# A change to a kernel

A Trainium2 kernel in Tile for eight cores. Each change is traced through the code before it is run; then its result is given, and at the end why.

## The inputs

From the reference program:

~~~python
kernel_name = 'mk_conv_preact_d4_conv_nchw2048_r4_1588b6'
~~~

The reference program's inputs, by name, type and shape, before any split over the cores:

~~~text
x: bfloat16 [4, 512, 16, 32]
L0_conv_gate_w: bfloat16 [8, 512]
L0_conv_w1: bfloat16 [8, 1024, 512]
L0_conv_w2: bfloat16 [8, 512, 1024]
L0_conv_w3: bfloat16 [8, 1024, 512]
L1_conv_w3: bfloat16 [512, 1, 3]
L1_conv_w7: bfloat16 [512, 1, 7]
L1_conv_w15: bfloat16 [512, 1, 15]
L1_conv_w_mix: bfloat16 [32, 96]
L2_conv_w3: bfloat16 [512, 1, 3]
L2_conv_w7: bfloat16 [512, 1, 7]
L2_conv_w15: bfloat16 [512, 1, 15]
L2_conv_w_mix: bfloat16 [32, 96]
L3_conv_w3: bfloat16 [512, 1, 3]
L3_conv_w7: bfloat16 [512, 1, 7]
L3_conv_w15: bfloat16 [512, 1, 15]
L3_conv_w_mix: bfloat16 [32, 96]
~~~

## The kernel

This version passes the check below.

~~~python
import contextlib
import numpy as np
import concourse.bass as bass
from concourse import mybir
from concourse.libnrt import PhysicalAddress, get_dma_mask_from_physical, logical_to_physical_core_id
BF = mybir.dt.bfloat16
F32 = mybir.dt.float32
I32 = mybir.dt.int32
U32 = mybir.dt.uint32
ALU = mybir.AluOpType
ACT = mybir.ActivationFunctionType
AX = mybir.AxisListType
GROUPS = [list(range(8))]
NT = 2048
D = 512
F = 1024
W = 96
TL = 32
CAP = 640
LEAD = 128
HP = LEAD + CAP
TAPS = (3, 7, 15)
JB = (2, 3, 5)
JU = (6, 10, 18)
J4 = (8, 12, 20)
NN = 76
NH = 12
NTOK = 304
NWARM = 4
NW1 = 4
def input_shard_spec():
    return {}
def _consts():
    p = np.arange(128)
    cb = np.zeros((128, 512), np.float32)
    cb[:, 0:128] = np.eye(128)
    cb[:, 128:256] = (p[:, None] > p[None, :])
    cb[:, 256:384] = 1.0
    cb[:, 384:512] = p[None, :]
    cf = np.zeros((128, 193), np.float32)
    cf[80:, 136] = 1.0
    cf[:, 0:128] = (p[:, None] // 16 == p[None, :] // 16) / 16.0
    cf[:, 128:136] = np.arange(8)[None]
    cf[:, 137:193] = -(np.arange(8)[None, :] > np.arange(7)[:, None]).astype(np.float32).reshape(1, 56)
    return cb, cf
def kernel(tc, ins, outs, dbg=None):
    nc = tc.nc
    V, S, PE, GP, SY = nc.vector, nc.scalar, nc.tensor, nc.gpsimd, nc.sync
    xin = ins["x"][:, :, :, :].rearrange("b t h d -> (b t) (h d)")
    cbn, cfn = _consts()
    import ml_dtypes
    btab = nc.inline_tensor(cbn.astype(ml_dtypes.bfloat16), name="btab")
    ftab = nc.inline_tensor(cfn, name="ftab")
    import ml_dtypes
    hm = np.zeros((8, 128, NN), np.float32)
    hm[0::2, :, 0:NH] = 1e28
    htab = nc.inline_tensor(hm.reshape(8, 128 * NN).astype(ml_dtypes.bfloat16), name="htab")
    with contextlib.ExitStack() as es:
        cp = es.enter_context(tc.sbuf_pool(name="cp", bufs=1))
        wk = es.enter_context(tc.sbuf_pool(name="wk", bufs=2))
        ps = es.enter_context(tc.psum_pool(name="ps", bufs=2))
        pid_s = SY.partition_id()
        pid_v = V.partition_id()
        ET = mybir.EngineType
        es.enter_context(tc.manual_schedule(engines={ET.PE, ET.Activation, ET.DVE, ET.Pool, ET.SP}))
        def evac(eng, out, in_):
            (S.copy if eng == "S" else V.tensor_copy)(out=out, in_=in_)
        x_own = cp.tile([128, 3, D], BF, name="x_own")
        SY.dma_start(x_own[:, 1:3, :], xin[bass.ds(pid_s * 256, 256), :].rearrange("(b p) d -> p b d", p=128))
        perm = cp.tile([128, 128], BF, name="perm")
        cb = cp.tile([128, 512], BF, name="cb")
        S.dma_start(cb[:], btab[:, :])
        cf = cp.tile([128, 193], F32, name="cf")
        S.dma_start(cf[:], ftab[:, :])
        gate = cp.tile([8, D], BF, name="gate")
        SY.dma_start(gate[:], ins["L0_conv_gate_w"][:, :])
        ident, tri, ones, iot = (cb[:, 128 * i:128 * i + 128] for i in range(4))
        gsum = cf[:, 0:128]
        iota8 = cf[:, 128:136]
        junk = cp.tile([128, 512], BF, name="junk")
        V.memset(junk[:], 0.0)
        xc = [cp.tile([128, HP], BF, name=f"xc{c}", tag=("Sel", "xd", "sq", "T12")[c]) for c in range(4)]
        for c in range(4):
            V.memset(xc[c][:].bitcast(F32), 0.0)
        mhalf = cp.tile([128, 4], F32, name="mhalf")
        V.memset(mhalf[:], -0.5)
        mine = cp.tile([128, 8], F32, name="mine")
        V.memset(mine[:], 0.0)
        V.memset(mine[:, bass.ds(pid_v, 1)], 1.0)
        onesn = cp.tile([128, 128], BF, name="onesn")
        GP.memset(onesn[:], 1.0 / 8192.0)
        epst = cp.tile([128, 1], F32, name="epst")
        GP.memset(epst[:], 1e-5)
        actw = wk.tile([128, 1], F32, name="actw")
        S.activation(out=actw[:], in_=mhalf[:, 0:1], func=ACT.Silu)
        w1r = cp.tile([128, 8, D], BF, name="w1r", tag="rawA")
        w32r = cp.tile([128, 2, 4096], BF, name="w32r", tag="rawBC")
        w3r = w32r[:, 0].rearrange("p (b d) -> p b d", b=8)
        w2r = w32r[:, 1].rearrange("p (b f) -> p b f", b=4)
        for w_, nm in ((w1r[:], "L0_conv_w1"), (w3r, "L0_conv_w3")):
            for h in range(2):
                SY.dma_start(w_[:, 4 * h:4 * h + 4, :], ins[nm][bass.ds(pid_s, 1), 512 * h:512 * h + 512, :].rearrange("o (b p) d -> p (o b) d", p=128))
        SY.dma_start(x_own[:, 0, :], xin[bass.ds((pid_s * 256 + (NT - 128)) % NT, 128), :])
        wmix = cp.tile([32, 3, 96], BF, name="wmix")
        traw = cp.tile([128, 3, 100], BF, name="traw")
        ROFF = (0, 12, 40)
        SOFF = (0, 24, 64)
        for l in range(3):
            SY.dma_start(wmix[:, l, :], ins[f"L{l+1}_conv_w_mix"][:, :])
            for s, k in enumerate(TAPS):
                SY.dma_start(traw[:, l, ROFF[s]:ROFF[s] + 4 * k].rearrange("p (h k) -> p h k", k=k), ins[f"L{l+1}_conv_w{k}"][:, :, :].rearrange("(h p) o k -> p h (o k)", p=128))
        def late_loads():
            SY.dma_start(hold[:], xs[1][0:1, 1, 7, :])
            SY.dma_start(w2r, ins["L0_conv_w2"][bass.ds(pid_s, 1), :, :].rearrange("o (b p) f -> p (o b) f", p=128))
            SY.dma_start(hbig[:], htab[bass.ds(pid_s, 1), :].rearrange("o (p f) -> (o p) f", p=128))
        hold = cp.tile([1, W], BF, name="hold")
        hbig = cp.tile([128, NN], BF, name="hbig")
        xs = [cp.tile([128, 2, 8, W], BF, name=f"xs{z}", tag=f"xs{z}") for z in range(2)]
        xr = [cp.tile([128, 2, 8, W], BF, name=f"xr{z}", tag=f"xr{z}") for z in range(2)]
        cnts = cp.tile([128, 8], BF, name="cnts")
        cnta = cp.tile([128, 8, 8], BF, name="cnta")
        ccx = tc.collective(replica_groups=GROUPS, shared_outs=[xr[0][:], xr[1][:], cnta[:]], sems=5)
        cc = ccx.__enter__()
        RP = cp.tile([128, 4, 3, 136], BF, name="RP")
        GP.memset(RP[:], 0.0)
        Ts = {}
        TAGS = {(1, 0): "w3T", (1, 1): "w2T", (2, 0): "xs0", (2, 1): "w1T", (2, 2): "rawBC"}
        def t_alloc(l, s, eng=GP):
            T = Ts[l, s] = cp.tile([128, 16, J4[s], 32], BF, name=f"T{l}{s}", tag=TAGS.get((l, s), f"T{l}{s}"))
            eng.memset(T[:, :, 0:2, :], 0.0)
        def warm(n, w=512):
            wup = ps.tile([128, 512], F32, name="wup", tag="Y")
            for _ in range(n):
                PE.matmul(wup[:, 0:w], lhsT=junk[:, 0:128], rhs=junk[:, 0:w], start=True, stop=True)
        for a in range(4):
            V.tensor_copy(out=perm[:, 32 * a:32 * a + 32], in_=cb[:, 32 * (3 - a):32 * (3 - a) + 32])
        warm(8)
        t_alloc(0, 2)
        gT = cp.tile([128, 4, 8], BF, name="gT")
        sg = cp.tile([128, 8], F32, name="sg")
        mrn = cp.tile([128, 3, 3], F32, name="mrn")
        Mk = cp.tile([128, 3, 8], BF, name="Mk")
        Wg = cp.tile([128, 3, 8], F32, name="Wg")
        def gating(bs, first):
            n = len(bs)
            sl_ = slice(bs[0], bs[0] + n)
            def t(name, shape, dt=F32):
                return wk.tile([128, n] + shape, dt, name=f"{name}{n}", bufs=1)
            xtp = ps.tile([128, 8, 128], BF, name="xtp", tag="Y")
            for i, b in enumerate(bs):
                for c in range(4):
                    PE.transpose(xtp[:, i * 4 + c, :], x_own[:, b, 128 * c:128 * c + 128], ident)
            xT = wk.tile([128, 8, 128], BF, name="xT", bufs=1)
            me = t("me", [2])
            if first:
                gtp = ps.tile([128, 4, 8], BF, name="gtp", tag="sm")
                for c in range(4):
                    PE.transpose(gtp[:, c, :], gate[:, 128 * c:128 * c + 128], ident[0:8, 0:8])
                scr = wk.tile([128, D], BF, name="scr", bufs=1)
                S.activation(out=scr[:], in_=x_own[:, 2, :], func=ACT.Copy, scale=1.0 / D, accum_out=me[:, 1, 0:1])
                S.activation(out=scr[:], in_=x_own[:, 2, :], func=ACT.Square, scale=D ** -0.5, accum_out=me[:, 1, 1:2])
            for i in range(n):
                S.copy(out=xT[:, 4 * i:4 * i + 4, :], in_=xtp[:, 4 * i:4 * i + 4, :])
            st6 = t("st6", [6])
            mv = t("mv", [2])
            V.bn_stats(out=st6[:, 0, :], in_=x_own[:, bs[0], :])
            V.bn_aggr(out=mv[:, 0, :], in_=st6[:, 0, :])
            V.tensor_copy(out=me[:, 0:1, 0], in_=mv[:, 0:1, 0])
            V.tensor_tensor(out=me[:, 0:1, 1], in0=mv[:, 0:1, 0], in1=mv[:, 0:1, 0], op=ALU.mult)
            V.tensor_tensor(out=me[:, 0:1, 1], in0=me[:, 0:1, 1], in1=mv[:, 0:1, 1], op=ALU.add)
            if first:
                V.tensor_copy(out=gT[:], in_=gtp[:])
            yield
            gps = ps.tile([128, 2 * n], F32, name="gps", tag="sm")
            PE.matmul(gps[:], lhsT=gsum, rhs=me[:].rearrange("p b k -> p (b k)"), start=True, stop=True)
            gm = t("gm", [2])
            V.tensor_copy(out=gm[:].rearrange("p b k -> p (b k)"), in_=gps[:])
            var = t("var", [])
            V.tensor_tensor(out=var[:], in0=gm[:, :, 0], in1=gm[:, :, 0], op=ALU.mult)
            V.tensor_scalar(out=mrn[:, sl_, 0], in0=gm[:, :, 0], scalar1=-1.0, scalar2=None, op0=ALU.mult)
            V.scalar_tensor_tensor(out=var[:], in0=gm[:, :, 1], scalar=1e-5, in1=var[:], op0=ALU.add, op1=ALU.subtract)
            GP.tensor_tensor(out=mrn[:, sl_, 1], in0=var[:], in1=mhalf[:, 0:n], op=ALU.pow)
            if not first:
                yield
            else:
                GP.tensor_tensor(out=mrn[:, sl_, 2], in0=mrn[:, sl_, 0], in1=mrn[:, sl_, 1], op=ALU.mult)
                sgp = ps.tile([128, 8], F32, name="sgp", tag="sm")
                for c in range(4):
                    PE.matmul(sgp[:], lhsT=ones, rhs=gT[:, c, :], start=(c == 0), stop=(c == 3))
                V.tensor_copy(out=sg[:], in_=sgp[:])
                wpiece(w1r, w1T, 0, 0, "S")
            lg = ps.tile([128, 3, 8], F32, name="lg", tag="sm")
            for i in range(n):
                for c in range(4):
                    PE.matmul(lg[:, i, :], lhsT=xT[:, i * 4 + c, :], rhs=gT[:, c, :], start=(c == 0), stop=(c == 3))
            m8 = t("m8", [8])
            ix = t("ix", [8], U32)
            lc = t("lc", [8])
            for i, b in enumerate(bs):
                V.scalar_tensor_tensor(out=lc[:, i, :], in0=sg[:], scalar=mrn[:, b, 0:1], in1=lg[:, i, :], op0=ALU.mult, op1=ALU.add)
            for i, b in enumerate(bs):
                V.max(out=m8[:, i, :], in_=lc[:, i, :])
            for i, b in enumerate(bs):
                V.max_index(out=ix[:, i, :], in_max=m8[:, i, :], in_values=lc[:, i, :])
            yield
            tk = t("tk", [2, 8])
            V.tensor_tensor(out=tk[:], in0=iota8.unsqueeze(1).unsqueeze(1).broadcast_to([128, n, 2, 8]), in1=ix[:, :, 0:2].unsqueeze(3).broadcast_to([128, n, 2, 8]), op=ALU.is_equal)
            V.tensor_tensor(out=Mk[:, sl_, :], in0=tk[:, :, 0, :], in1=tk[:, :, 1, :], op=ALU.add)
            yield
            if not first:
                V.tensor_tensor(out=mrn[:, sl_, 2], in0=mrn[:, sl_, 0], in1=mrn[:, sl_, 1], op=ALU.mult)
            yield
            dd = t("dd", [])
            V.tensor_tensor(out=dd[:], in0=m8[:, :, 0], in1=m8[:, :, 1], op=ALU.subtract)
            V.tensor_tensor(out=dd[:], in0=dd[:], in1=mrn[:, sl_, 1], op=ALU.mult)
            th = t("th", [])
            S.activation(out=th[:], in_=dd[:], func=ACT.Tanh, scale=0.5)
            yield
            gw = t("gw", [2])
            for k in range(2):
                V.tensor_scalar(out=gw[:, :, k], in0=th[:], scalar1=0.5 - k, scalar2=0.5, op0=ALU.mult, op1=ALU.add)
            V.tensor_tensor(out=tk[:], in0=tk[:], in1=gw[:].unsqueeze(3).broadcast_to([128, n, 2, 8]), op=ALU.mult)
            V.tensor_tensor(out=Wg[:, sl_, :], in0=tk[:, :, 0, :], in1=tk[:, :, 1, :], op=ALU.add)
            yield
        w1T = cp.tile([128, 4, F], BF, name="w1T", tag="w1T")
        w3T = cp.tile([128, 4, F], BF, name="w3T", tag="w3T")
        w2T = cp.tile([128, 8, D], BF, name="w2T", tag="w2T")
        def wpiece(wr, wT, h, c2, eng):
            tp = ps.tile([128, 2, 512], BF, name="tpw", tag="A", bufs=4)
            for c in range(2):
                for j in range(4):
                    PE.transpose(tp[:, c, 128 * j:128 * j + 128], wr[:, 4 * h + j, 128 * (2 * c2 + c):128 * (2 * c2 + c) + 128], ident)
            if eng is None:
                return tp
            evac(eng, wT[:, 2 * c2:2 * c2 + 2, 512 * h:512 * h + 512], tp[:])
        def w2piece(i, eng):
            tp = ps.tile([128, 1024], BF, name="tpw2", tag="Y")
            for f in range(2):
                for db in range(4):
                    PE.transpose(tp[:, 512 * f + 128 * db:512 * f + 128 * db + 128], w2r[:, db, 128 * (2 * i + f):128 * (2 * i + f) + 128], ident)
            evac(eng, w2T[:, 2 * i:2 * i + 2, :].rearrange("p f d -> p (f d)"), tp[:])
        G0 = gating([1, 2], True)
        next(G0)
        next(G0)
        xn0 = cp.tile([128, 2, D], BF, name="xn0")
        for b in range(2):
            GP.tensor_scalar(out=xn0[:, b, :], in0=x_own[:, 1 + b, :], scalar1=mrn[:, 1 + b, 1:2], scalar2=mrn[:, 1 + b, 2:3], op0=ALU.mult, op1=ALU.add)
        wpiece(w1r, w1T, 0, 1, "S")
        wpiece(w1r, w1T, 1, 0, "S")
        next(G0)
        SC = ps.tile([128, 3, 8], F32, name="SC", tag="sm")
        PE.matmul(SC[:, 1:3, :], lhsT=tri, rhs=Mk[:, 1:3, :], start=True, stop=False, skip_group_check=True)
        PE.matmul(SC[:, 1, :], lhsT=ones, rhs=Mk[:, 2, :], start=False, stop=True, skip_group_check=True)
        cntp = ps.tile([128, 8], F32, name="cntp", tag="sm")
        for b in (1, 2):
            PE.matmul(cntp[:], lhsT=ones, rhs=Mk[:, b, :], start=(b == 1), stop=(b == 2))
        cnt0 = cp.tile([128, 8], F32, name="cnt0")
        S.activation(out=cnt0[:], in_=cntp[:], func=ACT.Copy, bias=0.5)
        wpiece(w1r, w1T, 1, 1, "S")
        sla = wk.tile([128, 2, 8], F32, name="sla", bufs=1)
        V.tensor_scalar(out=sla[:], in0=Mk[:, 1:3, :], scalar1=1000.0, scalar2=float(W - 1 - 1000), op0=ALU.mult, op1=ALU.add)
        next(G0)
        sl2 = wk.tile([128, 16, 2], BF, name="sl2", bufs=1)
        V.tensor_tensor(out=sl2[:], in0=sla[:].rearrange("p b e -> p (b e)").unsqueeze(2).broadcast_to([128, 16, 2]), in1=SC[:, 1:3, :].rearrange("p b e -> p (b e)").unsqueeze(2).broadcast_to([128, 16, 2]), op=ALU.subtract)
        P = cp.tile([128, 2, 8, W], BF, name="P", tag="P")
        for b in range(2):
            V.tensor_tensor(out=P[:, b].rearrange("p e (x y) -> p e x y", y=2),
                            in0=iot[:, 0:W].rearrange("p (x y) -> p x y", y=2).unsqueeze(1).broadcast_to([128, 8, W // 2, 2]),
                            in1=sl2[:, 8 * b:8 * b + 8, :].unsqueeze(2).broadcast_to([128, 8, W // 2, 2]), op=ALU.is_equal)
        V.tensor_scalar(out=cnts[:], in0=cnt0[:], scalar1=float(1 << 24), scalar2=float(1 << 24), op0=ALU.add, op1=ALU.subtract)
        inc_c = cc.remote_dma_broadcast_einops(cnta[:], cnts[:], remote_sem=cc.sems[4], repeat="R p f -> S p R f")
        if True:
            incs = []
            for c in range(4):
                z, ci = c // 2, c % 2
                dps = [ps.tile([128, 4 * W], F32, name="dp", **(dict(tag="A", bufs=4) if ci else dict(tag="Y"))) for _ in range(2)]
                for b in range(2):
                    for eh in range(2):
                        PE.matmul(dps[eh][:], lhsT=xn0[:, b, 128 * c:128 * c + 128], rhs=P[:, b, 4 * eh:4 * eh + 4, :].rearrange("p e w -> p (e w)"), start=(b == 0), stop=(b == 1))
                for eh in range(2):
                    evac("SV"[eh], xs[z][:, ci, 4 * eh:4 * eh + 4, :], dps[eh][:].rearrange("p (e w) -> p e w", w=W))
                incs.append(cc.remote_dma_broadcast_einops(xr[z][:, ci], xs[z][:, ci], remote_sem=cc.sems[c], rearrange="R P S F -> S P R F"))
            cc.wait_inc(cc.sems[4], inc_c, acquire=[cnta[:]])
            for c in range(4):
                cc.wait_inc(cc.sems[c], incs[c], acquire=[xr[c // 2][:, c % 2]])
        ccx.__exit__(None, None, None)
        sfx = wk.tile([128, 7, 8], F32, name="sfx", bufs=1)
        V.scalar_tensor_tensor(out=sfx[:], in0=cnta[:, :, bass.ds(pid_v, 1)].rearrange("p s o -> p o s").broadcast_to([128, 7, 8]), scalar=float(W),
                               in1=cf[:, 137:193].rearrange("p (d s) -> p d s", d=7), op0=ALU.min, op1=ALU.mult)
        sfr = wk.tile([128, 7], F32, name="sfr", bufs=1)
        V.tensor_reduce(out=sfr[:], in_=sfx[:], axis=AX.X, op=ALU.add)
        qi = cp.tile([128, 7], I32, name="qi")
        V.tensor_scalar(out=qi[:], in0=sfr[:], scalar1=float(HP - 128), scalar2=0.0, op0=ALU.add, op1=ALU.max)
        late_loads()
        for b in range(4):
            for s, K in enumerate(TAPS):
                GP.tensor_copy(out=RP[:, b, :, SOFF[s]:SOFF[s] + 4 * JU[s]].rearrange("p l (h u) -> p l h u", u=JU[s])[:, :, :, b:b + K],
                               in_=traw[:, :, ROFF[s]:ROFF[s] + 4 * K].rearrange("p l (h k) -> p l h k", k=K))
        for h in range(2):
            for c2 in range(2):
                tpl = wpiece(w3r, w3T, h, c2, "SVSS"[2 * h + c2])
        _, qv = nc.values_load_multi_w_load_instructions(qi[0:1, :], engines=(ET.DVE, ET.PE), min_val=0, max_val=HP - 128, skip_runtime_bounds_check_because="qi is clamped at 0 and is HP - 128 less a sum of counts")
        def close_up(c, d):
            V.tensor_copy(out=xc[c][:, 32:HP][:, bass.ds(qv[d], W)] if d < 7 else xc[c][:, HP - W:HP], in_=xr[c // 2][:, c % 2, d, :])
        steps = [[(0, r), (1, r)] for r in range(4)] + [[(0, r), (1, r), (2, r - 4)] for r in range(4, 8)] + [[(2, r), (3, r - 4)] for r in range(4, 8)] + [[(3, r)] for r in range(4, 8)]
        for i, row in enumerate(steps):
            for c, r in row:
                close_up(c, 7 - r)
        wsel = cp.tile([128, 4, 408, 2], BF, name="wsel")
        def taps(h4):
            tp = ps.tile([128, 512], F32, name="tapp", tag="Y")
            for b in range(4):
                PE.matmul(tp[32 * b:32 * b + 32, 0:408], lhsT=ident[:, 32 * h4:32 * h4 + 32], rhs=RP[:, b].rearrange("p l n -> p (l n)"), start=True, stop=True, skip_group_check=True)
            S.copy(out=wsel[:, h4], in_=tp[:, 0:408].unsqueeze(2).broadcast_to([128, 408, 2]))
        wmT = cp.tile([128, 3, 3, 32], BF, name="wmT")
        mp = ps.tile([128, 9, 32], F32, name="mp", tag="sm")
        for i in range(9):
            for b in range(4):
                PE.matmul(mp[32 * b:32 * b + 32, i, :], lhsT=wmix[:, i // 3, 32 * (i % 3):32 * (i % 3) + 32], rhs=ident[0:32, 0:32], start=(i == 0), stop=(i == 8), skip_group_check=True)
        S.copy(out=wmT[:].rearrange("p l i c -> p (l i) c"), in_=mp[:])
        warm(NW1)
        G1 = gating([0], False)
        next(G1)
        rel = cp.tile([128, 3, 8], F32, name="rel")
        late = cp.tile([128, 3, 8], BF, name="late")
        lred = cp.tile([128, 1], F32, name="lred")
        full = cp.tile([128, 1], I32, name="full")
        yr2 = cp.tile([128, 4096], BF, name="yr2", tag="rawA")
        ys2 = cp.tile([128, 4096], BF, name="ys2", tag="w1T")
        YC = ((0, 256), (256, 128), (384, 128))
        ZC = ((0, 0), (0, 1), (1, 0), (2, 0))
        yr, ys = ([t_[:, 8 * c0:8 * (c0 + cw)].rearrange("p (e c) -> p e c", e=8) for c0, cw in YC] for t_ in (yr2, ys2))
        Sel = cp.tile([128, 8, 4, NN], BF, name="Sel", tag="Sel")
        sTb = {1: cp.tile([128, 8, 128], BF, name="sT1", tag="P"), 2: cp.tile([128, 8, 128], BF, name="sT2", tag="xs1"), 0: cp.tile([128, 8, 128], BF, name="sT0")}
        def sel_build(b, e4):
            for e in range(e4 * 4, e4 * 4 + 4):
                V.tensor_scalar(out=sTb[b][:, e, :], in0=iot, scalar1=rel[:, b, e:e + 1], scalar2=Wg[:, b, e:e + 1], op0=ALU.is_equal, op1=ALU.mult)
        def sel_piece(b, e4, eng):
            tp = ps.tile([128, 4, 128], BF, name="tp", tag="A", bufs=4)
            for k in range(4):
                PE.transpose(tp[:, k, :], sTb[b][:, e4 * 4 + k, :], ident)
            n0, n1, t0 = (0, NH, 80) if b == 0 else (NH + 32 * (b - 1), NH + 32 * b, 0)
            evac(eng, Sel[:, e4 * 4:e4 * 4 + 4, :, n0:n1], tp[:, :, t0:].rearrange("p e (n a) -> p e a n", a=4))
        t_alloc(0, 1)
        t_alloc(0, 0)
        cch = tc.collective(replica_groups=GROUPS, shared_outs=[yr2[:]], sems=3)
        ccy = cch.__enter__()
        def t_chunks(l, eng, s, hs=range(16)):
            if (l, s) not in Ts:
                t_alloc(l, s, eng)
            T = Ts[l, s]
            for h in hs:
                r = (16 * s + h) % 3
                o0 = l * 136 + SOFF[s] + (h // 4) * JU[s]
                eng.tensor_tensor(out=T[:, h, 2:, :].rearrange("p u (x y) -> p u x y", y=2),
                                  in0=wsel[:, h % 4, o0:o0 + JU[s], :].unsqueeze(2).broadcast_to([128, JU[s], 16, 2]),
                                  in1=wmT[:, l, r, :].rearrange("p (x y) -> p x y", y=2).unsqueeze(1).broadcast_to([128, JU[s], 16, 2]), op=ALU.mult)
                yield 0.05 + 0.0176 * JU[s]
        def all_chunks(lst):
            for l, s in lst:
                yield from t_chunks(l, V, s)
        chunks = all_chunks([(0, 2), (0, 1), (0, 0), (1, 2)])
        def fill(us):
            while us > 0:
                c = next(chunks, None)
                if c is None:
                    return
                us -= c
        hT = cp.tile([128, 8, HP], BF, name="hT", tag="hT")
        HC = CAP // 2
        SB = [(1, 0), (1, 1), (2, 0), (2, 1), (0, 0), (0, 1)]
        def extra(i):
            if i == 2:
                next(G1)
            if i == 3:
                next(G1)
            if i == 4:
                next(G1)
                next(G1)
                V.tensor_scalar(out=Mk[:, 0, :], in0=Mk[:, 0, :], scalar1=cf[:, 136:137], scalar2=None, op0=ALU.mult)
                next(G0)
                next(G1)
            if i == 6:
                PE.matmul(SC[:, 0, :], lhsT=tri, rhs=Mk[:, 0, :], start=True, stop=True, skip_group_check=True)
                V.tensor_scalar(out=rel[:], in0=SC[:], scalar1=-1.0, scalar2=float(TL + W - 1), op0=ALU.mult, op1=ALU.add)
                V.tensor_tensor(out=rel[:, 0, :], in0=rel[:, 0, :], in1=cnts[:], op=ALU.subtract)
                next(G0)
            if i == 7:
                next(G1)
                V.tensor_scalar(out=late[:, 0, :], in0=rel[:, 0, :], scalar1=0.0, scalar2=None, op0=ALU.is_lt)
                V.tensor_scalar(out=late[:, 1:3, :], in0=rel[:, 1:3, :], scalar1=float(TL), scalar2=None, op0=ALU.is_lt)
                V.tensor_tensor(out=late[:], in0=late[:], in1=Mk[:], op=ALU.mult)
            if i == 8:
                lsum = ps.tile([128, 24], F32, name="lsum", tag="sm")
                PE.matmul(lsum[:], lhsT=ones, rhs=late[:].rearrange("p b e -> p (b e)"), start=True, stop=True)
                tot = wk.tile([128, 8], F32, name="tot", bufs=1)
                V.tensor_reduce(out=tot[:], in_=cnta[:].rearrange("p s e -> p e s"), axis=AX.X, op=ALU.add)
                lall = wk.tile([128, 32], F32, name="lall", bufs=1)
                V.tensor_scalar(out=lall[:, 24:32], in0=tot[:], scalar1=float(CAP), scalar2=None, op0=ALU.is_gt)
                V.tensor_copy(out=lall[:, 0:24], in_=lsum[:])
                V.tensor_reduce(out=lred[:], in_=lall[:], axis=AX.X, op=ALU.add)
                V.tensor_copy(out=full[:], in_=lred[:])
            if i < 4:
                taps(i)
                list(t_chunks(2, GP, 0, range(i, 16, 4)))
            if 4 <= i < 8:
                w2piece(i - 4, "S")
            if 8 <= i < 14:
                sel_build(*SB[i - 8])
            if i == 4:
                list(t_chunks(2, GP, 2))
            if 2 <= i < 8:
                fill(0.5)
            if i >= 14:
                fill(0.8)
        def up(pp, f, hh, c):
            for i, wT in enumerate((w1T, w3T)):
                PE.matmul(pp[i][:], lhsT=wT[:, c, 128 * f:128 * f + 128], rhs=xc[c][:, LEAD + HC * hh:LEAD + HC * hh + HC], start=(c == 0), stop=(c == 3))
        ahead = [[ps.tile([128, HC], F32, name=f"pp{i}", tag="A", bufs=4) for i in range(2)] for _ in range(2)]
        for c in range(4):
            for hh in range(2):
                up(ahead[hh], 0, hh, c)
        for f in range(8):
            for hh in range(2):
                pp = ahead[hh] if f == 0 else [ps.tile([128, HC], F32, name=f"pp{i}", tag="A", bufs=4) for i in range(2)]
                if f:
                    for c in range(4):
                        up(pp, f, hh, c)
                sl = wk.tile([128, HC], BF, name="sl", bufs=3)
                S.activation(out=sl[:], in_=pp[0][:], func=ACT.Silu)
                V.tensor_tensor(out=hT[:, f, LEAD + hh * HC:LEAD + hh * HC + HC], in0=sl[:], in1=pp[1][:], op=ALU.mult)
                extra(2 * f + hh)
        if True:
            cc = ccy
            incs = []
            yT = [cp.tile([128, 2, HP], BF, name=f"yT{i}", tag=f"xr{i}") for i in range(2)]
            for i in range(2):
                V.memset(yT[i][:, :, 0:LEAD], 0.0)
            def to_slots(c, engs):
                tp = ps.tile([128, 8, 128], BF, name="tpy", tag="Y")
                for d in range(8):
                    PE.transpose(tp[:, d, :], yT[c // 2][:, c % 2, bass.ds(qv[d], 128) if d < 7 else slice(HP - 128, HP)], ident)
                z, ci = ZC[c]
                n = 8 // len(engs)
                for i, eng in enumerate(engs):
                    evac(eng, ys[z][:, n * i:n * i + n, 128 * ci:128 * ci + 128], tp[:, n * i:n * i + n, :])
            def yexchange(z):
                incs.append(cc.remote_dma_broadcast_einops(yr[z], ys[z], remote_sem=cc.sems[z], rearrange="R P S F -> S P R F"))
            for c in range(4):
                for hh in range(2):
                    yp = ps.tile([128, HC], F32, name="yp", tag="A", bufs=4)
                    for f in range(8):
                        PE.matmul(yp[:], lhsT=w2T[:, f, 128 * c:128 * c + 128], rhs=hT[:, f, LEAD + HC * hh:LEAD + HC * hh + HC], start=(f == 0), stop=(f == 7))
                    evac("S", yT[c // 2][:, c % 2, LEAD + HC * hh:LEAD + HC * hh + HC], yp[:])
                    if c == 0 and hh == 0:
                        t_alloc(1, 2)
                    if hh == 0 and c:
                        to_slots(c - 1, "S" if c < 3 else "SV")
                        if c == 1:
                            t10 = t_chunks(1, GP, 0)
                            for _ in range(4):
                                next(t10)
                        if c > 1:
                            yexchange(c - 2)
                            for _ in range(5 if c == 2 else 3):
                                next(t10)
                    if c == 3 and hh == 0:
                        over = nc.values_load(full[0:1, 0:1], engines=(ET.PE, ET.Activation, ET.DVE, ET.SP, ET.Pool), min_val=0, max_val=1 << 20)
                    if 2 * c + hh < 6:
                        sel_piece(*SB[2 * c + hh], "S")
                    fill(1.6 if c < 3 else 0.4)
            to_slots(3, "S")
            yexchange(2)
            for z in range(3):
                cc.wait_inc(cc.sems[z], incs[z], acquire=[yr[z]])
        cch.__exit__(None, None, None)
        xd = cp.tile([128, 4, 384], BF, name="xd", tag="xd")
        acc = cp.tile([128, 3, D], F32, name="acc", tag="w2T")
        fb = cp.tile([128, 12, 512], BF, name="fb", tag="hT")
        wge = cp.tile([128, 3, 1], F32, name="wge")
        with tc.If(over != 0, preferred_fallthrough_block=False):
            for b in range(3):
                V.tensor_scalar(out=fb[:, 0, :], in0=x_own[:, b, :], scalar1=mrn[:, b, 1:2], scalar2=mrn[:, b, 2:3], op0=ALU.mult, op1=ALU.add)
                tp = ps.tile([128, 4, 128], BF, name="tpd", tag="Y")
                for c in range(4):
                    PE.transpose(tp[:, c, :], fb[:, 0, 128 * c:128 * c + 128], ident)
                S.copy(out=xd[:, :, 128 * b:128 * b + 128], in_=tp[:])
                V.tensor_copy(out=acc[:, b, :], in_=x_own[:, b, :])
            with tc.For_i(0, 8, 1) as e:
                V.tensor_copy(out=wge[:], in_=Wg[:, :, bass.ds(e, 1)])
                with tc.For_i(0, F, 128) as f:
                    raw = fb[:, 0:3, :]
                    wt = fb[:, 6:9, :]
                    SY.dma_start(raw[:, 0, :], ins["L0_conv_w1"][bass.ds(e, 1), bass.ds(f, 128), :].rearrange("o f d -> (o f) d"))
                    SY.dma_start(raw[:, 1, :], ins["L0_conv_w3"][bass.ds(e, 1), bass.ds(f, 128), :].rearrange("o f d -> (o f) d"))
                    SY.dma_start(raw[:, 2, :].rearrange("p (b f) -> p b f", b=4), ins["L0_conv_w2"][bass.ds(e, 1), :, bass.ds(f, 128)].rearrange("o (b p) f -> p (o b) f", p=128))
                    for k in range(3):
                        tp = ps.tile([128, 4, 128], BF, name="tpd", tag="Y")
                        for c in range(4):
                            PE.transpose(tp[:, c, :], raw[:, k, 128 * c:128 * c + 128], ident)
                        evac("SVS"[k], wt[:, k, :], tp[:].rearrange("p c f -> p (c f)"))
                    pp = [ps.tile([128, 384], F32, name=f"ppd{k}", tag="A", bufs=4) for k in range(2)]
                    for k in range(2):
                        for c in range(4):
                            PE.matmul(pp[k][:], lhsT=wt[:, k, 128 * c:128 * c + 128], rhs=xd[:, c, :], start=(c == 0), stop=(c == 3))
                    S.activation(out=fb[:, 9, 0:384], in_=pp[0][:], func=ACT.Silu)
                    V.tensor_tensor(out=fb[:, 10, 0:384], in0=fb[:, 9, 0:384], in1=pp[1][:], op=ALU.mult)
                    for b in range(3):
                        yb = ps.tile([128, 512], F32, name="yb", tag="sm")
                        PE.matmul(yb[:], lhsT=fb[:, 10, 128 * b:128 * b + 128], rhs=wt[:, 2, :], start=True, stop=True)
                        V.scalar_tensor_tensor(out=acc[:, b, :], in0=yb[:], scalar=wge[:, b, :], in1=acc[:, b, :], op0=ALU.mult, op1=ALU.add)
            for b in range(3):
                V.tensor_copy(out=x_own[:, b, :], in_=acc[:, b, :])
            V.memset(Sel[:], 0.0)
        fill(99)
        list(t10)
        t11 = t_chunks(1, GP, 1)
        for _ in range(8):
            next(t11)
        S.activation(out=actw[:], in_=epst[:], func=ACT.Sqrt)
        cv5 = cp.tile([128, 4, 16, NN], BF, name="cv5", tag="hT")
        xb = cp.tile([128, 16, NN], BF, name="xb0", tag="P")
        sq = cp.tile([128, 16, NN], BF, name="sq", tag="sq")[:]
        def stat_tiles():
            return [ps.tile([128, NN], F32, name=f"stp{k}", tag=("sm", "Y")[k]) for k in range(2)]
        stp = stat_tiles()
        def square(xb, h0, h1, n0):
            S.activation(out=sq[:, h0:h1, n0:], in_=xb[:, h0:h1, n0:], func=ACT.Square)
        def stats(stp, xb, heads, n0, first, last):
            for k, src in ((0, xb), (1, sq)):
                for i, h in enumerate(heads):
                    PE.matmul(stp[k][:, n0:], lhsT=onesn[:], rhs=src[:, h, n0:], start=(first and k == 0 and i == 0), stop=(last and i == len(heads) - 1), skip_group_check=True)
        def halo_stats(stp, n0):
            PE.matmul(stp[1][:, n0:NN], lhsT=ones, rhs=hbig[:, n0:], start=True, stop=False, skip_group_check=True)
        identp = ident.rearrange("p (n a) -> p a n", a=4)
        xnat = cp.tile([128, 4, 4, NN], BF, name="xnat", tag="xr1")
        sqn = sq.rearrange("p (c a) n -> p c a n", a=4)
        cpts = []
        for c in range(4):
            cpt = ps.tile([128, NTOK], F32, name="cpt", tag="A", bufs=4)
            cpts.append(cpt)
            cp3 = cpt[:].rearrange("p (a n) -> p a n", a=4)
            cc_ = slice(128 * c, 128 * c + 128)
            PE.matmul(cp3[:, :, 0:NH], lhsT=x_own[:, 0, cc_], rhs=identp[:, :, 20:32], start=True, stop=False, skip_group_check=True)
            for b in range(2):
                PE.matmul(cp3[:, :, NH + 32 * b:NH + 32 * b + 32], lhsT=x_own[:, 1 + b, cc_], rhs=identp, start=False, stop=False, skip_group_check=True)
        def relayout(c, pieces, c0=None):
            c0 = c if c0 is None else c0
            for i in pieces:
                q, hh = 3 - i // 4, i % 4
                (GP.tensor_copy if c == 3 and i > 11 else S.copy if (c == 2 and i > 11) or (c == 3 and i < 10) else V.tensor_copy)(out=xb[32 * q:32 * q + 32, 4 * c0 + hh:4 * c + 4:4, :], in_=xnat[32 * hh:32 * hh + 32, c0:c + 1, 3 - q, :])
        def nstats(c):
            for k, src in ((0, xnat), (1, sqn)):
                for a in range(4):
                    PE.matmul(stp[k][:], lhsT=onesn[:], rhs=src[:, c, a, :], start=(k == 0 and c == 0 and a == 0), stop=(c == 3 and a == 3), skip_group_check=True)
        halo_stats(stp, 0)
        for c in range(4):
            z, ci = ZC[c]
            for e in range(8):
                PE.matmul(cpts[c][:], lhsT=yr[z][:, e, 128 * ci:128 * ci + 128], rhs=Sel[:, e].rearrange("p a n -> p (a n)"), start=False, stop=(e == 7), skip_group_check=True)
            evac("SVSS"[c], xnat[:, c].rearrange("p a n -> p (a n)"), cpts[c][:])
            S.activation(out=sqn[:, c].rearrange("p a n -> p (a n)"), in_=cpts[c][:], func=ACT.Square)
            if c == 1:
                relayout(1, range(16), 0)
            if c == 2:
                relayout(2, range(16))
            if c > 1:
                nstats(c - 2)
        nstats(2)
        nstats(3)
        relayout(3, (10, 11, 12, 13, 14, 15, 0, 1, 2, 3))
        list(t11)
        list(t_chunks(2, GP, 1))
        if dbg is not None:
            SY.dma_start(dbg["x1"][:, :], xb[:].rearrange("p h n -> p (h n)"))
        def warm2():
            wt = ps.tile([128, 512], F32, name="wt", tag="Y")
            for _ in range(NWARM):
                PE.matmul(wt[:], lhsT=ident, rhs=cb[:], start=True, stop=True)
        warm2()
        for l in range(3):
            n0 = 4 * l
            nw = NN - n0
            ng = 19 - l
            red = wk.tile([128, 2, 19], F32, name="red")
            for k in range(2):
                V.tensor_reduce(out=red[:, k, l:], in_=stp[k][:, n0:].rearrange("p (g f) -> p g f", f=4), axis=AX.X, op=ALU.add)
            m2 = wk.tile([128, 19], F32, name="m2")
            S.activation(out=m2[:, l:], in_=red[:, 0, l:], func=ACT.Square)
            vv = wk.tile([128, 19], F32, name="vv")
            V.scalar_tensor_tensor(out=vv[:, l:], in0=red[:, 1, l:], scalar=1e-5, in1=m2[:, l:], op0=ALU.add, op1=ALU.subtract)
            rn = wk.tile([128, 19], F32, name="rn")
            re = wk.tile([128, 2, 19, 4], BF, name="re")
            S.copy(out=re[:, 1, l:, :], in_=red[:, 0, l:].unsqueeze(2).broadcast_to([128, ng, 4]))
            V.reciprocal(out=rn[:, l:], in_=vv[:, l:])
            if l == 0:
                relayout(3, range(4, 7))
            S.activation(out=re[:, 0, l:, :], in_=rn[:, l:].unsqueeze(2).broadcast_to([128, ng, 4]), func=ACT.Sqrt)
            if l == 0:
                relayout(3, range(7, 10))
            ref = re[:].rearrange("p k g f -> p k (g f)")
            xn = cv5[:, 2 + l % 2]
            def center(g):
                hs = slice(4 * g, 4 * g + 4)
                V.tensor_tensor(out=xn[:, hs, n0:], in0=xb[:, hs, n0:], in1=ref[:, 1, n0:].unsqueeze(1).broadcast_to([128, 4, nw]), op=ALU.subtract)
            def scale(g):
                hs = slice(4 * g, 4 * g + 4)
                V.tensor_tensor(out=xn[:, hs, n0:], in0=xn[:, hs, n0:], in1=ref[:, 0, n0:].unsqueeze(1).broadcast_to([128, 4, nw]), op=ALU.mult)
            GO = ((0, 1, 2, 3), (1, 2, 3, 0), (3, 0, 1, 2))[l]
            center(GO[0])
            scale(GO[0])
            center(GO[1])
            center(GO[2])
            scale(GO[1])
            scale(GO[2])
            center(GO[3])
            scale(GO[3])
            n1 = n0 + 4
            if l < 2:
                xb2 = cv5[:, l]
                stp = stat_tiles()
                halo_stats(stp, n1)
            else:
                xb2 = cp.tile([128, 16, NN], BF, name="xb3", tag="xr0")[:]
                of = outs[0][:, :, :, :].rearrange("b t h d -> (b t) (h d)").rearrange("(s n a) c -> n s a c", s=8, a=4)
                PIECE = ((0, 0, 64), (8, 0, 64))
                fo = [cp.tile([w, 4, 8, 32], BF, name=f"fo{i}", tag=("Sel", "xs1", "xr1")[i]) for i, (h, c, w) in enumerate(PIECE)]
                fin = [cp.tile([PIECE[i][2], 8, 1024], BF, name=f"fin{i}", tag=tag) for i, tag in enumerate(("T01", "w3T"))]
                cco = es.enter_context(tc.collective(replica_groups=GROUPS, shared_outs=[t_[:] for t_ in fin], sems=2))
                def to_tokens(i, h0, nh, c0, w, eng, tag):
                    tp = ps.tile([w, 4, 128], F32, name="tpo", tag=tag)
                    for k in range(nh):
                        PE.matmul(tp[:, k, :], lhsT=xb2[:, h0 + k, NH + c0:NH + c0 + w], rhs=perm[:], start=(k == 0), stop=(k == nh - 1), skip_group_check=True)
                    evac(eng, fo[i][:, :, h0 % 8:h0 % 8 + nh, :], tp[:, 0:nh].rearrange("p h (a d) -> p a h d", a=4))
                def send(i):
                    for arm in tc.SwitchCoreId([ET.Pool], n=256):
                        me = arm.logical % 8
                        phys = [logical_to_physical_core_id(arm.logical - me + r, arm.node_id_4) for r in range(8)]
                        masks = [get_dma_mask_from_physical(p, phys[0]) for p in phys]
                        to = PhysicalAddress.from_phys(phys[0], node_id=arm.node_id_4)
                        if me:
                            cco.remote_dma(fin[i][:, me, :], fo[i][:].rearrange("p a h d -> p (a h d)"), remote_sem=cco.sems[i], pid=to.pnc, routing_id=to.rid, dma_engine_mask=masks[me])
                        else:
                            cco.wait_entry_barrier(synchronizes=[fin[i][:, 1:, :]])
                            cco.wait_inc(cco.sems[i], sum(bin(m).count("1") for m in masks[1:]), acquire=[fin[i][:, 1:, :]])
            def conv(cv, h0, nh, c0, w, res, mid):
                first = True
                for hh in range(nh):
                    if hh == nh // 2:
                        mid()
                    h = h0 + hh
                    o = cv[:, hh, c0:c0 + w]
                    if res:
                        PE.matmul(o, lhsT=ident, rhs=xb[:, h, c0:c0 + w], start=first, stop=False, skip_group_check=True)
                        first = False
                    for i3 in range(3):
                        i_ = 3 * h + i3
                        s, hs = i_ // 16, i_ % 16
                        J = JB[s]
                        Th = Ts[l, s][:, hs, :, :].rearrange("p u d -> p (u d)")
                        for j in range(J):
                            jj = J - 1 - j
                            rhs = xn[:, hs, c0 - j:c0 + w - j]
                            PE.matmul(o, lhsT=Th[:, 128 * jj:128 * jj + 128], rhs=rhs, start=first, stop=(hh == nh - 1 and i3 == 2 and jj == 0), skip_group_check=True)
                            first = False
            def add(cv, h0, nh, c0, w):
                V.tensor_tensor(out=xb2[:, h0:h0 + nh, c0:c0 + w], in0=cv[:, :, c0:c0 + w], in1=xb[:, h0:h0 + nh, c0:c0 + w], op=ALU.add)
            if l == 2:
                SEG = ((0, 4, 4, 0, 64), (0, 0, 4, 0, 64), (1, 12, 4, 0, 64), (1, 8, 2, 0, 64), (1, 10, 2, 0, 64))
                def mid_of(k):
                    def mid():
                        if 1 <= k < 3:
                            to_tokens(*SEG[k - 1], "S", ("Y", "sm")[k % 2])
                            if k == 2:
                                send(0)
                        if k == 4:
                            to_tokens(*SEG[2], "S", "sm")
                    return mid
                for k, (i, h0, nh, c0, w) in enumerate(SEG):
                    cv = ps.tile([128, nh, NN], F32, name="cv", tag="A", bufs=4)
                    conv(cv, h0, nh, NH + c0, w, False, mid_of(k))
                    add(cv, h0, nh, NH + c0, w)
                to_tokens(*SEG[3], "V", "Y")
                to_tokens(*SEG[4], "S", "sm")
                send(1)
                break
            HG = ((12, 4), (8, 4), (4, 4), (2, 2), (0, 2)) if l else ((0, 4), (4, 4), (8, 4), (12, 2), (14, 2))
            pe_res = ((4,), (3, 4))[l]
            for g, (h0, nh) in enumerate(HG):
                cv = ps.tile([128, nh, NN], F32, name="cv", tag="A", bufs=4)
                conv(cv, h0, nh, n1, NN - n1, g in pe_res, lambda: None)
                if g in pe_res:
                    S.copy(out=xb2[:, h0:h0 + nh, n1:], in_=cv[:, :, n1:])
                    S.activation(out=sq[:, h0:h0 + nh, n1:], in_=cv[:, :, n1:], func=ACT.Square)
                else:
                    add(cv, h0, nh, n1, NN - n1)
                    square(xb2, h0, h0 + nh, n1)
                if True:
                    for gps_ in {1: ((0,),), 2: ((1,),), 4: ((2, 3), (4,))}.get(g, ()):
                        stats(stp, xb2, [h for gp in gps_ for h in range(HG[gp][0], sum(HG[gp]))], n1, gps_ == (0,), gps_ == (4,))
            warm2()
            xb = xb2
        def own(eng, i):
            h, c, w = PIECE[i]
            eng.dma_start(of[c:c + w, 0, :, 32 * h:32 * h + 256], fo[i][:].rearrange("p a h d -> p a (h d)"))
        def others(eng, i, a):
            h, c, w = PIECE[i]
            eng.dma_start(of[c:c + w, 1:, a, 32 * h:32 * h + 256], fin[i][:, 1:, 256 * a:256 * a + 256])
        for i in range(2):
            with tc.If(pid_s == 0):
                own(SY, i)
                for a in range(4):
                    others(SY, i, a)
~~~

## The check

Each version is built for the chip and then run in the instruction-level simulator with its race detector on. The run must end, and the outputs must be finite and agree with the reference within bounds. A version can fail by a data race, a semaphore race, a deadlock, NaN or inf, wrong values, a read of memory that it has not written, or a refusal by the build. The simulator fills memory that was never written with NaN and refuses most reads of bytes that still belong to an earlier tile. Tile gives a tile its slot at its first write; tiles of one tag take their slots in the order in which the code first writes them, while other ready work may be reordered; a deadlock over slots is found when the kernel is built.

## Change 1, to the kernel above

~~~diff
--- before.py
+++ after.py
@@ -213,6 +213,7 @@
             dd = t("dd", [])
             V.tensor_tensor(out=dd[:], in0=m8[:, :, 0], in1=m8[:, :, 1], op=ALU.subtract)
             V.tensor_tensor(out=dd[:], in0=dd[:], in1=mrn[:, sl_, 1], op=ALU.mult)
+            yield
             th = t("th", [])
             S.activation(out=th[:], in_=dd[:], func=ACT.Tanh, scale=0.5)
             yield
@@ -343,6 +344,7 @@
             evac(eng, Sel[:, e4 * 4:e4 * 4 + 4, :, n0:n1], tp[:, :, t0:].rearrange("p e (n a) -> p e a n", a=4))
         t_alloc(0, 1)
         t_alloc(0, 0)
+        t_alloc(1, 0)
         cch = tc.collective(replica_groups=GROUPS, shared_outs=[yr2[:]], sems=3)
         ccy = cch.__enter__()
         def t_chunks(l, eng, s, hs=range(16)):
@@ -380,6 +382,9 @@
                 V.tensor_scalar(out=Mk[:, 0, :], in0=Mk[:, 0, :], scalar1=cf[:, 136:137], scalar2=None, op0=ALU.mult)
                 next(G0)
                 next(G1)
+            if i == 5:
+                next(G0)
+                next(G1)
             if i == 6:
                 PE.matmul(SC[:, 0, :], lhsT=tri, rhs=Mk[:, 0, :], start=True, stop=True, skip_group_check=True)
                 V.tensor_scalar(out=rel[:], in0=SC[:], scalar1=-1.0, scalar2=float(TL + W - 1), op0=ALU.mult, op1=ALU.add)
@@ -390,7 +395,7 @@
                 V.tensor_scalar(out=late[:, 0, :], in0=rel[:, 0, :], scalar1=0.0, scalar2=None, op0=ALU.is_lt)
                 V.tensor_scalar(out=late[:, 1:3, :], in0=rel[:, 1:3, :], scalar1=float(TL), scalar2=None, op0=ALU.is_lt)
                 V.tensor_tensor(out=late[:], in0=late[:], in1=Mk[:], op=ALU.mult)
-            if i == 8:
+            if i == 10:
                 lsum = ps.tile([128, 24], F32, name="lsum", tag="sm")
                 PE.matmul(lsum[:], lhsT=ones, rhs=late[:].rearrange("p b e -> p (b e)"), start=True, stop=True)
                 tot = wk.tile([128, 8], F32, name="tot", bufs=1)
@@ -400,9 +405,9 @@
                 V.tensor_copy(out=lall[:, 0:24], in_=lsum[:])
                 V.tensor_reduce(out=lred[:], in_=lall[:], axis=AX.X, op=ALU.add)
                 V.tensor_copy(out=full[:], in_=lred[:])
-            if i < 4:
-                taps(i)
-                list(t_chunks(2, GP, 0, range(i, 16, 4)))
+            if i < 2:
+                taps(i + 2)
+                list(t_chunks(2, GP, 0, range(i + 2, 16, 4)))
             if 4 <= i < 8:
                 w2piece(i - 4, "S")
             if 8 <= i < 14:
@@ -413,19 +418,23 @@
                 fill(0.5)
             if i >= 14:
                 fill(0.8)
-        def up(pp, f, hh, c):
-            for i, wT in enumerate((w1T, w3T)):
-                PE.matmul(pp[i][:], lhsT=wT[:, c, 128 * f:128 * f + 128], rhs=xc[c][:, LEAD + HC * hh:LEAD + HC * hh + HC], start=(c == 0), stop=(c == 3))
+        def up(pp, f, hh, c, i):
+            PE.matmul(pp[i][:], lhsT=(w1T, w3T)[i][:, c, 128 * f:128 * f + 128], rhs=xc[c][:, LEAD + HC * hh:LEAD + HC * hh + HC], start=(c == 0), stop=(c == 3))
         ahead = [[ps.tile([128, HC], F32, name=f"pp{i}", tag="A", bufs=4) for i in range(2)] for _ in range(2)]
         for c in range(4):
             for hh in range(2):
-                up(ahead[hh], 0, hh, c)
+                for i in range(2):
+                    up(ahead[hh], 0, hh, c, i)
+            if c < 2:
+                taps(c)
+                list(t_chunks(2, GP, 0, range(c, 16, 4)))
         for f in range(8):
             for hh in range(2):
                 pp = ahead[hh] if f == 0 else [ps.tile([128, HC], F32, name=f"pp{i}", tag="A", bufs=4) for i in range(2)]
                 if f:
-                    for c in range(4):
-                        up(pp, f, hh, c)
+                    for i in range(2):
+                        for c in range(4):
+                            up(pp, f, hh, c, i)
                 sl = wk.tile([128, HC], BF, name="sl", bufs=3)
                 S.activation(out=sl[:], in_=pp[0][:], func=ACT.Silu)
                 V.tensor_tensor(out=hT[:, f, LEAD + hh * HC:LEAD + hh * HC + HC], in0=sl[:], in1=pp[1][:], op=ALU.mult)
@@ -514,8 +523,9 @@
             V.memset(Sel[:], 0.0)
         fill(99)
         list(t10)
-        t11 = t_chunks(1, GP, 1)
-        for _ in range(8):
+        t11 = t_chunks(1, GP, 1, range(12))
+        t11v = t_chunks(1, V, 1, range(12, 16))
+        for _ in range(5):
             next(t11)
         S.activation(out=actw[:], in_=epst[:], func=ACT.Sqrt)
         cv5 = cp.tile([128, 4, 16, NN], BF, name="cv5", tag="hT")
@@ -570,7 +580,6 @@
         nstats(3)
         relayout(3, (10, 11, 12, 13, 14, 15, 0, 1, 2, 3))
         list(t11)
-        list(t_chunks(2, GP, 1))
         if dbg is not None:
             SY.dma_start(dbg["x1"][:, :], xb[:].rearrange("p h n -> p (h n)"))
         def warm2():
@@ -694,10 +703,14 @@
                     S.activation(out=sq[:, h0:h0 + nh, n1:], in_=cv[:, :, n1:], func=ACT.Square)
                 else:
                     add(cv, h0, nh, n1, NN - n1)
+                    if l == 0:
+                        next(t11v)
                     square(xb2, h0, h0 + nh, n1)
                 if True:
                     for gps_ in {1: ((0,),), 2: ((1,),), 4: ((2, 3), (4,))}.get(g, ()):
                         stats(stp, xb2, [h for gp in gps_ for h in range(HG[gp][0], sum(HG[gp]))], n1, gps_ == (0,), gps_ == (4,))
+            if l == 0:
+                list(t_chunks(2, GP, 1))
             warm2()
             xb = xb2
         def own(eng, i):
~~~

### Trace

1. The hunks in order.
 - `gating`: one more `yield` between the `dd` products and `th`.
 - `t_alloc(1, 0)` after `t_alloc(0, 0)`: a Pool memset of `T10[:, :, 0:2, :]`. `TAGS[(1, 0)]` is `"w3T"`, in pool `cp`, `bufs=1`.
 - `extra(5)`: `next(G0)`, `next(G1)`.
 - `lsum`/`full` move from i == 8 to i == 10 (PSUM tag `sm`).
 - `taps` and T20 chunks for h4 = 2, 3 at i = 0, 1; for h4 = 0, 1 inside the `ahead` loop (PSUM tag `Y`, Pool).
 - `up` takes `i`; for f > 0 all four `w1T` matmuls come before the four `w3T` ones.
 - T11: heads 0 to 11 on Pool, 12 to 15 on Vector through `t11v`, with five early Pool chunks.
 - T21's chunks move from before `warm2()` to the end of layer 0; `next(t11v)` follows each `add` of layer 0.

2. Generator counts. G0 has its third and fourth yields taken by the `next(G0)` calls after the w1 pieces and after `sla`. At i == 4 it now stops after `dd`, at i == 5 after `th`, at i == 6 after `Wg`. G1 stops at its first yield before the loop, at i == 2 after the pow, at i == 3 after `max_index`. The three calls at i == 4 reach `Mk`, `mrn[..., 2]` and `dd`; i == 5 reaches `th`, i == 7 reaches `Wg`. The first reader of `Wg` is `sel_build` at i == 8. The counts close, with no StopIteration.

3. The new allocation: does `T10` take a slot that is still in use? `w3T = cp.tile([128, 4, F], BF, name="w3T", tag="w3T")` is first written by the `wpiece(w3r, w3T, ...)` calls, so it holds the only slot. Its readers are `lhsT=(w1T, w3T)[i][:, c, 128 * f:...]`. Those run from the `ahead` loop (f = 0) to f = 7, hh = 1, and all of them stand after the new `t_alloc(1, 0)` in the code. The tile is released only after all its accessors, the last being the `w3T` matmul of f = 7, hh = 1, c = 3. So the memset `eng.memset(T[:, :, 0:2, :], 0.0)` on Pool must wait for that matmul. Before the change this memset came from `t_chunks(1, GP, 0)` at c == 1 of the down projection, after every `up`. A late memset is no fault by itself; the question is what stands behind it on Pool.

4. Pool's order. `tc.manual_schedule(engines={ET.PE, ET.Activation, ET.DVE, ET.Pool, ET.SP})` names Pool, so its instructions are taken to keep code order; the body of that call is not printed. Behind the T10 memset on Pool stand, in order: T20's memset and chunks for h4 = 0, 1 (the `ahead` loop), those for 2, 3 (i = 0, 1), then at i == 2 G1's `GP.tensor_tensor(out=mrn[:, sl_, 1], in0=var[:], in1=mhalf[:, 0:n], op=ALU.pow)` with `sl_` = 0:1. The first `next(G1)` before the loop ends at the first `yield`, in front of this line, so the pow is not issued earlier. It therefore waits behind a memset that waits for f = 7.

5. Does anything before f = 7 need the pow? At i == 4 the second `next(G1)` issues `V.tensor_tensor(out=mrn[:, sl_, 2], in0=mrn[:, sl_, 0], in1=mrn[:, sl_, 1], op=ALU.mult)`, and the third multiplies `dd` by `mrn[:, sl_, 1]`. Both read the pow's output. They sit on Vector after the `hT` product of i = 4 (f = 2, hh = 0). Vector's queue is strict FIFO, and is named in the manual schedule, so the product of i = 5 stands behind them.

6. Does the tensor engine then stop? Each `pp` pair takes two of the four slots of tag `A`.
 - First trips: i = 0 and 1 are the `ahead` tiles, filling all four; i = 2 reuses those of i = 0 once its Silu and product are done.
 - Middle: i = 5's matmuls run in the slots of i = 3; i = 6 takes those of i = 4, whose product is in front of the blocked instruction.
 - i = 7 (f = 3, hh = 1) needs i = 5's pair. `in1=pp[1][:]` of that product is unexecuted, so the `w3T` slot of the pair is never released.
 - Last: the matmuls of i = 7 to 15 never issue, so f = 7 never reads `w3T`.
The cycle is: T10 memset → last `w3T` read → tag `A` slot → `hT` product of i = 5 → `mrn` multiply on Vector → pow on Pool → T10 memset. No input value enters it.

7. Could the same shape be harmless? The unchanged `list(t_chunks(2, GP, 2))` at i == 4 takes tag `rawBC` while `w2piece(1)` to `w2piece(3)` still read `w2r` at i = 5 to 7. There Pool waits too, but G1's pow at i == 2 stands in front of it. The segments of `gating` issued at i = 4 to 7 use only Vector and ScalarE, so no engine needs Pool before i == 7. That wait ends; the new one has the pow behind it, so the difference is exactly this edge.

8. The other places, briefly.
 - `taps(0)` and `taps(1)` in the `ahead` loop use tag `Y`, drained by `S.copy`; `RP` was filled before the collective. `fill` starts at i = 2, after all four `wsel` blocks. No fault.
 - `range(c, 16, 4)` has h % 4 == c, the block just written.
 - `up` for f > 0: two accumulation groups in two separate PSUM tiles, each starting at c = 0 and stopping at c = 3.
 - `full` at i == 10 still precedes `values_load` at c == 3.
 - `t11v` yields four chunks, and layer 0 has four groups outside `pe_res` (g = 0 to 3), so heads 12 to 15 are all written before layer 1's `conv`.
 - T21 takes tag `w1T` after `ys2`, whose sends precede; its first reader is layer 2.

9. Weighing. The early `t_alloc(1, 0)` closes a wait cycle over the single `w3T` slot, on any schedule that keeps Pool's and Vector's code order. It stands ahead of every other changed place and depends on no data. A way out would be Pool being allowed to move the pow in front of the blocked memset, which the manual schedule speaks against. The forecast is a deadlock, found when the kernel is built.

Verdict before the run: it deadlocks (chance of passing: 4 in 100).

### Result

The version deadlocked.

~~~text
concourse.bass_interp.DeadlockException: Deadlock detected!
Tile T10_546 (needed by I-547, InstMemset from kernel.py::130) is waiting for a slot of tag 'w3T' of pool 'cp' (bufs=1); all of that tag's slots are held by w3T_194.
If the tiles on a line above must be live at the same time, raise bufs= for their tag or give some of them another tag.
Core 0, ins I-548, InstRemoteDMABroadcastHostgenTriggerAnt from kernel.py::349 deadlocked waiting for instruction I-547, InstMemset from kernel.py::130 to start in instruction I-548
Core 0, ins I-549, InstRegisterAlu from kernel.py::349 deadlocked waiting for instruction I-548, InstRemoteDMABroadcastHostgenTriggerAnt from kernel.py::349 to start in instruction I-549
Core 0, ins I-566, InstMemset from kernel.py::130 deadlocked waiting for instruction I-549, InstRegisterAlu from kernel.py::349 to start in instruction I-566
Core 0, ins I-567, InstTensorTensor from kernel.py::357 deadlocked waiting for instruction I-566, InstMemset from kernel.py::130 to start in instruction I-567
Core 0, ins I-568, InstTensorTensor from kernel.py::357 deadlocked waiting for instruction I-567, InstTensorTensor from kernel.py::357 to start in instruction I-568
Core 0, ins I-569, InstTensorTensor from kernel.py::357 deadlocked waiting for instruction I-568, InstTensorTensor from kernel.py::357 to start in instruction I-569
Core 0, ins I-583, InstTensorTensor from kernels/tile_own_703b
~~~

## Trying a fix

Steps 3 to 6 found this fault: `T10_546` is the early `t_alloc(1, 0)`, whose memset I-547 needs the slot of `w3T_194`. I-548, the collective's broadcast at line 349, already waits behind it on Pool. The memset must follow every `up`. The message is cut after I-583.

~~~diff
--- before.py
+++ after.py
@@ -345,5 +345,4 @@
         t_alloc(0, 1)
         t_alloc(0, 0)
-        t_alloc(1, 0)
         cch = tc.collective(replica_groups=GROUPS, shared_outs=[yr2[:]], sems=3)
         ccy = cch.__enter__()
@@ -464,4 +463,5 @@
                     if c == 0 and hh == 0:
                         t_alloc(1, 2)
+                        t_alloc(1, 0)
                     if hh == 0 and c:
                         to_slots(c - 1, "S" if c < 3 else "SV")
~~~

The memset of `T10` now comes after the last `w3T` matmul in code order, beside that of `T12`, and still before `t10` starts at c == 1. The collective's entry and the pow no longer stand behind it. The generator counts, the four `t11v` chunks and the slots of tags `sm`, `Y` and `w1T` close. The remaining risk is a second fault in the moved taps or T21 chunks that the deadlock hid; it looks small. Chance of passing: 88 in 100.

The patched version passed the check.

The pass confirms that the early memset was the deadlock's cause; moving it behind all `up` calls cures the fault. It gives up only the memset's early place in the code: `T10` could never be zeroed ahead of the up projection, because `w3T` holds the slot until its last read there. "The memset must follow every `up`" is too strong: nothing behind it on Pool may be needed before the last `w3T` read, so a place after G1's pow at i == 2 may do, untried. No run tested the patched version on a chip.

## Why change 1 failed

A tag with one slot gives it to a new tile only after the old tile's last reader, and Pool keeps code order under `tc.manual_schedule`. The first half agrees with the message, which has the slot held by `w3T_194`; the second is what the message's chain shows. Before the change `T10` was first written at c == 1 of the down projection, so everything that the up projection needed from Pool already stood in front of the waiting memset.

On a chip. The build stops while the instructions are being ordered, so no program exists and nothing reaches a chip.

The trace in hindsight. The forecast was right. Step 3 found the slot still in use; steps 4 to 6 closed a cycle, though step 6 is inexact about its last link. The Silu of i = 5 does not wait for Vector's blocked multiply, so only the `pp[1]` slot of that pair stays held, and the slots alone would let the `w1T` matmuls of i = 7 issue. What stops them is the matmul into `SC[:, 0, :]` at i == 6, which step 6 leaves out: it waits for the masked `Mk[:, 0, :]` that stands behind the blocked multiply on Vector.

Step 4 is false in its list: "Behind the T10 memset on Pool stand, in order: T20's memset and chunks". By the message a remote DMA trigger and a register instruction, both from the entry of the second collective, come first. The cycle through the pow is unchanged.

Recounted and right: G0's and G1's yields, four tag `A` slots in two pairs, i = 7 as f = 3, hh = 1, and four groups for `t11v`.

Step 4 assumed Pool's code order from an unprinted body; the message, with each instruction waiting for the previous to start, bears it out. The links through pow and Vector lie beyond the cut message and rest on the code. The patched version's pass supports step 8's acceptance of the other hunks, taken together.

To carry over. When a first write is moved to where all slots of its tag are still held, find the last reader of the tile whose slot it needs, then check whether anything queued behind that write on the same engine is needed, through any chain of engines, before that reader can run.
